# A change to a kernel

A Trainium2 kernel in raw Bass. Each change is traced through the code before it is run; then its result is given, and at the end why.

## The inputs

From the reference program:

~~~python
kernel_name = 'mk_prb_d2_jaxref_r8_5e99e5'
~~~

The reference program's inputs, by name, type and shape:

~~~text
L0_attn_x: float32 [8, 1024, 128]
L0_attn_g1: float32 [128]
L0_attn_b1: float32 [128]
L0_attn_Wqkv_a: float32 [128, 384]
L0_attn_bqkv_a: float32 [384]
L0_attn_Wp_a: float32 [128, 128]
L0_attn_bp_a: float32 [128]
L0_attn_Wqkv_s: float32 [128, 384]
L0_attn_bqkv_s: float32 [384]
L0_attn_Wo_s: float32 [128, 128]
L0_attn_bo_s: float32 [128]
L0_attn_Wo: float32 [128, 128]
L0_attn_bo: float32 [128]
L0_attn_gm: float32 [128]
L0_attn_bm: float32 [128]
L0_attn_W1: float32 [128, 512]
L0_attn_b1m: float32 [512]
L0_attn_W2: float32 [512, 128]
L0_attn_b2m: float32 [128]
L0_ffn_router_w: float32 [128, 8]
L0_ffn_router_b: float32 [8]
L0_ffn_w1: float32 [8, 128, 256]
L0_ffn_b1: float32 [8, 256]
L0_ffn_w2: float32 [8, 256, 128]
L0_ffn_b2: float32 [8, 128]
L1_attn_Wg_w: float32 [128, 128]
L1_attn_Wg_b: float32 [128]
L1_attn_Wr_w: float32 [128, 128]
L1_attn_Wr_b: float32 [128]
L1_attn_Wk_w: float32 [128, 128]
L1_attn_Wk_b: float32 [128]
L1_attn_Wv_w: float32 [128, 128]
L1_attn_Wv_b: float32 [128]
L1_attn_Wo_w: float32 [128, 128]
L1_attn_Wo_b: float32 [128]
L1_attn_mg: float32 [128]
L1_attn_mr: float32 [128]
L1_attn_mk: float32 [128]
L1_attn_mv: float32 [128]
L1_attn_w: float32 [16, 8]
L1_attn_u: float32 [16, 8]
L1_ffn_router_w: float32 [8, 128]
L1_ffn_w1: float32 [8, 128, 512]
L1_ffn_w2: float32 [8, 512, 128]
~~~

## The kernel

This version passes the check below. Parts that the changes do not touch are left out, as marked.

~~~python
from contextlib import ExitStack
import concourse.bass as bass
from concourse import mybir
ALU = mybir.AluOpType
ACT = mybir.ActivationFunctionType
F32 = mybir.dt.float32
BF16 = mybir.dt.bfloat16
U32 = mybir.dt.uint32
I32 = mybir.dt.int32
AX_X = mybir.AxisListType.X
P = 128
GT = 4
GC = GT * P
# ... lines 14 to 16 left out
ARENA = 18880
REG = 16384
def build(nc, I, out):
    B, L, D = I["L0_attn_x"].shape
    H = I["L1_attn_w"].shape[0]
    E = D // H
    TILES = B * L // P
    NG = TILES // GT
    EX = I["L0_ffn_w1"].shape[0]
    F0 = I["L0_ffn_w1"].shape[2]
    F1 = I["L1_ffn_w1"].shape[2]
    FM = I["L0_attn_W1"].shape[1]
    C0, C1, CM = F0 // P, F1 // P, FM // P
# ... lines 30 to 36 left out
    NT = 2 * TILES + EX
    XR = 8
    assert NT % XR == 0 and REG >= B * L + P * EX
    hT_d = nc.dram_tensor("hT_d", [NG, P, GC], F32, kind="Internal").ap()
    xs_d = [nc.dram_tensor(f"xs_d{i}", [EX * REG, D], F32, kind="Internal").ap() for i in range(2)]
# ... lines 42 to 44 left out
    with ExitStack() as ctx:
        def sb(name, shape, dt=F32):
            return ctx.enter_context(nc.sbuf_tensor(name, shape, dt))
        def sem(name):
            return ctx.enter_context(nc.semaphore(name))
        X = sb("X", [P, TILES, D])
# ... lines 51 to 54 left out
        cum = [sb(f"cum{i}", [P, (1 + i) * GT + 1, EX]) for i in range(2)]
        prod = sb("prod", [P, 2, 2 * GT, EX])
        dtmp = sb("dtmp", [P, 2, 2 * GT])
        ones = sb("ones", [P, P])
        ebase = sb("ebase", [P, EX])
# ... lines 60 to 84 left out
        fb1 = sb("fb1", [P, EX, C0])
# ... lines 86 to 97 left out
        big = [sb(f"big{i}", [P, H * GC // 2]) for i in range(4)]
# ... lines 99 to 118 left out
        arena = sb("arena", [P, ARENA])
        used = [0]
        def carve(*shape, dt=F32):
            n = 1
            for d in shape:
                n *= d
            w = n if dt == F32 else (n + 1) // 2
            a = arena[:, used[0]:used[0] + w]
            used[0] += w
            assert used[0] <= ARENA, used[0]
            if dt != F32:
                a = a.bitcast(dt)
            if len(shape) == 2:
                a = a.rearrange("p (a b) -> p a b", a=shape[0])
            if len(shape) == 3:
                a = a.rearrange("p (a b c) -> p a b c", a=shape[0], b=shape[1])
            return a
# ... lines 136 to 144 left out
        used[0] = 0
# ... lines 146 to 171 left out
        used[0] = 0
        xT = carve(L + 4)
        DF = carve(2, GC)
        MX = [big[2][:, i * 4 * GC:(i + 1) * 4 * GC].rearrange("p (c t) -> p c t", c=4) for i in range(2)]
        YN = [[big[3][:, (2 * i + q) * GC:(2 * i + q + 1) * GC].rearrange("p (j f) -> p j f", j=GT) for q in range(2)] for i in range(2)]
# ... lines 177 to 180 left out
        WK = carve(GC)
        RW = carve(GC)
        SQ = carve(GC)
# ... lines 184 to 210 stand in the diff
        assert used[0] <= ARENA, used
        ring = [ctx.enter_context(nc.psum_tensor(f"ring{i}", [P, 2, GC], F32)) for i in range(2)]
        psA = ctx.enter_context(nc.psum_tensor("psA", [P, GT, P], F32))
        psL = ctx.enter_context(nc.psum_tensor("psL", [P, GT, P], F32))
        psT = ctx.enter_context(nc.psum_tensor("psT", [P, GT, P], F32))
        psY = ctx.enter_context(nc.psum_tensor("psY", [P, GC], F32))
        SETUP = 5
        N_CONSTS = 43
        START = 64
        counters = []
        def counter(name):
            counters.append(sem(name))
            return counters[-1]
        class S:
            dturn = counter("dturn")
            dfree = counter("dfree")
            aturn = counter("aturn")
            afree = counter("afree")
# ... lines 229 to 234 left out
            hn = counter("hn")
# ... lines 236 to 266 left out
            ols = counter("ols")
# ... lines 268 to 301 left out
            facc = counter("facc")
            fact = counter("fact")
            fdown = counter("fdown")
            fup = counter("fup")
            rank = [counter("rank0"), counter("rank1")]
            dread = counter("dread")
            cum = [counter("cum0"), counter("cum1")]
            dest = [counter("dest0"), counter("dest1")]
# ... lines 310 to 315 stand in the diff
            tbl = counter("tbl")
            tab = counter("tab")
            ytab = counter("ytab")
            gath = [sem(f"gath{i}") for i in range(4)]
            comb = counter("comb")
            xs = [counter(f"xs{i}") for i in range(8)]
            ys = [counter("ys0"), counter("ys1")]
            xtp = counter("xtp")
            xt = counter("xt")
            wu = counter("wu")
            wd = counter("wd")
            mup = counter("mup")
            mact = counter("mact")
            mdn = counter("mdn")
            my = counter("my")
            hT_out = [counter("hT_out0"), counter("hT_out1")]
            sent = [counter("sent0"), counter("sent1")]
            fx = [counter("fx0"), counter("fx1")]
# ... lines 334 to 346 left out
            waits_alone = sem("waits_alone")
            ffnw = [sem("ffnw0"), sem("ffnw1")]
        def h_e(ap):
            return ap.rearrange("p (h e) -> p h e", e=E)
        N2 = NG // 2
# ... lines 352 to 358 left out
        def first(t):
# ... lines 360 to 372 left out
        dturn, aturn = {}, {}
        for g in PERIODS:
            for j in range(GT):
                for q in range(8):
# ... lines 377 to 383 left out
                    if 0 <= t - 1 < TILES and q in (4, 6):
                        dturn["lo"[q // 2 - 2], t - 1] = len(dturn)
                    if preps(g):
                        if at == (0, 7) or at == (1, 1):
                            aturn["p", n, j] = len(aturn)
                        if at >= (1, 3) and at <= (1, 6):
                            aturn["p", n, q - 1] = len(aturn)
                        if at == (1, 2) or at >= (1, 7) and at <= (2, 2):
                            dturn["p", n, 8 * j + q - 10] = len(dturn)
                        if at == (3, 0):
# ... lines 394 to 399 stand in the diff
        W1 = big[3][:, EX * DW:EX * DW + FM].rearrange("p (c f) -> p c f", c=CM)
# ... lines 401 to 430 stand in the diff
                    m = T.matmul(ring[i][:, c, :], W1[:, 2 * i + c, :], fx[par], start=True, stop=True)
                m.then_inc(S.fup, 1)
            def down(g, par):
                pe.wait_ge(S.fact, 4 * g + 4 + START)
                pe.wait_ge(S.facc, g - 1 + START)
                for j in range(GT):
                    for c in range(CM):
                        T.matmul(psO[par][:, j, :], HS[par][:, c, j * P:(j + 1) * P], W2[:, c, :], start=(c == 0), stop=False)
                    m = T.matmul(psO[par][:, j, :], ones_row[:, :], b2m_row[:, :], start=False, stop=True)
                m.then_inc(S.fdown, 1)
# ... lines 441 to 453 left out
        def mlp_act(act):
            V = nc.scalar
            with act.Fori(0, N2) as b:
                for par in range(2):
                    g = 2 * b + par
                    act.wait_ge(S.fdown, g - 1 + START)
                    for i in range(2):
                        act.wait_ge(S.fup, 2 * g + i + 1 + START)
                        for c in range(2):
                            V.activation(HS[par][:, 2 * i + c, :], ring[i][:, c, :], ACT.Gelu, bias=b1m[:, 2 * i + c:2 * i + c + 1])\
                                .then_inc(S.fact, 1)
# ... lines 465 to 476 stand in the diff
            base = (tiles + 1) * n + START
            c = cum[layer]
            if layer == 0 and n > 0:
                pool.wait_ge(S.dturn, dturn["r", n - 1] + 1 + START)
            if layer == 1:
                pool.wait_ge(S.rank[1], n + START)
            pool.sem_inc(S.waits_alone, 1)
            V.tensor_copy(c[:, 0, :], c[:, tiles, :]).then_inc(S.cum[layer], 1)
            pool.wait_ge(S.rt1 if layer else S.rt0, osum_at)
            pool.sem_inc(S.waits_alone, 1)
# ... lines 487 to 496 left out
        def destinations(dve, layer, n, o, read):
            V = nc.vector
            tiles = (1 + layer) * GT
            base = 4 * n + START
# ... lines 501 to 505 left out
        def destinations_end(dve, layer, n):
            V = nc.vector
            tiles = (1 + layer) * GT
            base = 4 * n + START
# ... lines 510 to 517 left out
        def scatter(pool, layer, n, slot, src):
# ... lines 519 to 521 left out
            for k in range(2):
                for j in range(tiles):
                    nc.gpsimd.indirect_dma_start(out=xs_d[layer][:, :],
                                                 out_offset=bass.IndirectOffsetOnAxis(ap=didx[layer][slot][:, k, j:j + 1], axis=0),
                                                 in_=src(j), in_offset=None).then_inc(S.scat[layer][slot], 16)
        def clear_ends(pool, layer):
            pool.wait_ge(S.zero, 2 * layer + 2 + START)
            pool.sem_inc(S.waits_alone, 1)
            for e in range(EX):
                nc.gpsimd.indirect_dma_start(out=xs_d[layer][:, :], out_offset=bass.IndirectOffsetOnAxis(ap=zidx[:, e:e + 1], axis=0),
                                             in_=prod[:, :, :, :].rearrange("p a b c -> p (a b c)"), in_offset=None).then_inc(S.zeros, 16)
        def totals(pe, layer, bank):
            T = nc.tensor
            n = (NG, B)[layer]
# ... lines 536 to 587 stand in the diff
                sp.wait_ge(S.scat[layer][q], 16 * TILES)
# ... lines 589 to 609 stand in the diff
        def moe_pool(pool, layer):
            V = nc.gpsimd
            first = NT * layer
# ... lines 613 to 630 stand in the diff
            early(0, 0, 0)
            early(1, 1, 0)
            middle(0, 0)
# ... lines 634 to 647 stand in the diff
            first = NT * layer
            chunks = CH[layer]
            def turn(i, s, k):
                pe.wait_ge(S.xs[s], 16 * (NT // XR * layer + k + 1) + START)
                pe.wait_ge(S.xt, first + i - 1 + START)
                T.transpose(ring[1][:, s % 2, 0:P], XB[:, s, :], ident[:, :]).then_inc(S.xtp, 1)
            def up(i, s):
                pe.wait_ge(S.xt, first + i + 1 + START)
# ... lines 656 to 689 stand in the diff
            def features(i, s, k):
                dve.wait_ge(S.xtp, first + i + 1 + START)
                dve.wait_ge(S.mup, first + i - 1 + START)
                V.tensor_copy(XTm[s % 2], ring[1][:, s % 2, 0:P]).then_inc(S.xt, 1)
            def result(i, s, k):
                dve.wait_ge(S.mdn, first + i + 1 + START)
# ... lines 696 to 702 stand in the diff
                pass
            moe_steps(dve, features, nothing, result)
# ... lines 705 to 716 stand in the diff
            for k in range(2):
                if k == 1:
                    dve.wait_ge(S.comb, 8 * (NG * layer + n) + 4 + START)
                for j in range(GT):
                    t = GT * n + j
                    V.scalar_tensor_tensor(out=X[:, t, :], in0=src[:, k, j, :], scalar=wk[layer][:, t, k:k + 1], in1=X[:, t, :],
                                           op0=ALU.mult, op1=ALU.add).then_inc(S.comb, 1)
        def tail_sp(sp):
            for n in range(NG):
                sp.wait_ge(S.comb, 8 * (NG + n + 1) + START)
                sp.sem_inc(S.waits_alone, 1)
                sp.dma_start(out_d[n], X[:, n * GT:(n + 1) * GT, :]).then_inc(S.out, 16)
            sp.wait_ge(S.out, 16 * NG)
        def tail_pool(pool):
# ... lines 731 to 743 stand in the diff
        def mixer_order(prologue, batch):
# ... lines 745 to 750 stand in the diff
                pool.wait_ge(S.lnc, 12 * n + 8 + START)
                pool.sem_inc(S.waits_alone, 1)
                V.tensor_scalar(rstd, mv[:, :, 1], EPS, 1.0, ALU.add, ALU.mult).then_inc(S.lnc_rstd, 1)
                pool.wait_ge(S.lnc_rstd, 2 * n + 1 + START)
                pool.sem_inc(S.waits_alone, 1)
                V.tensor_tensor(rstd, rstd, half[:, :], ALU.pow).then_inc(S.lnc_rstd, 1)
            def differences(b):
                pool.wait_ge(S.xT, 2 * b + 2 + START)
                pool.sem_inc(S.waits_alone, 1)
                pool.wait_ge(S.xT0, b + 1 + START)
                pool.sem_inc(S.waits_alone, 1)
                for q in range(2):
                    V.tensor_tensor(DF[:, q, :], xT[:, 1 + q * GC:1 + (q + 1) * GC], xT[:, q * GC:(q + 1) * GC], ALU.subtract)\
                        .then_inc(S.diff, 1)
            def gate(n, q):
                pool.wait_ge(S.cs, n + 1 + START)
                pool.sem_inc(S.waits_alone, 1)
                pool.wait_ge(S.rs, n + 2 - q + START)
                pool.sem_inc(S.waits_alone, 1)
# ... lines 770 to 802 stand in the diff
        def mixer_act(act):
            V = nc.scalar
            def features(n, q):
# ... lines 806 to 808 left out
                if q == 1:
                    act.wait_ge(S.xT, n + 1 + START)
                    V.activation(xT[:, 0:1], xT[:, L:L + 1], ACT.Copy).then_inc(S.xT0, 1)
# ... lines 812 to 844 left out
                V.activation(RS, RS, ACT.Exp, scale=-0.5).then_inc(S.rs, 2)
            mixer_order(prologue, batch)
# ... lines 847 to 853 stand in the diff
                    V.bn_stats(st6[:, j, :], X[:, bass.ds(n * GT + j, 1), :].rearrange("p a d -> p (a d)")).then_inc(S.lnc, 1)
                dve.wait_ge(S.lnc, 12 * n + 4 + START)
                dve.sem_inc(S.waits_alone, 1)
# ... lines 857 to 896 left out
            def add(n):
                dve.wait_ge(S.mo, n + 1 + START)
                xg = X[:, bass.ds(n * GT, GT), :]
# ... lines 900 to 906 left out
            def batch(b, follows, more):
# ... lines 908 to 928 left out
                destinations(dve, 1, b, psY[:, 160:160 + 2 * GT * EX], S.dread)
                dve.wait_ge(S.dread, b + 1 + START)
                destinations_end(dve, 1, b)
                centred(n + 1, 1)
# ... lines 933 to 939 stand in the diff
            T = nc.tensor
            def features(n, q):
# ... lines 942 to 984 left out
            def batch(b, follows, more):
# ... lines 986 to 998 left out
                rank_of(pe, 1, b, psY[:, 160:160 + 2 * GT * EX]).then_inc(S.rank[1], 1)
                centre(n + 1)
                if more:
                    router(n + 2, 0, b + 1)
# ... lines 1003 to 1048 stand in the diff
            pass
        def state_of(t):
            b, r = divmod(t, 2 * GT)
# ... lines 1052 to 1055 left out
        def _(sp):
            def load(dst, src, scattered=False):
                sp.dma_start(dst, src, allow_slow_non_contiguous=scattered).then_inc(S.loaded, 16)
                n_load[0] += 16
# ... lines 1060 to 1092 left out
            def stack(n, pair):
                s, par = n % 3, n % 2
# ... lines 1095 to 1103 left out
                row = 0
# ... lines 1105 to 1121 left out
            def hidden_store(n):
                sp.wait_ge(S.hT, n + 1 + START)
                sp.dma_start(hT_d[n], hT).then_inc(S.hT_out[n % 2], 16)
            def first_weights():
                sp.wait_ge(S.aturn, aturn["s", TILES - GT, 7] + 1 + START)
                sp.dma_start(w_up[0][:, :, 0:F0], I["L0_ffn_w1"].rearrange("e d f -> d e f")).then_inc(S.ffnw[0], 16)
                for c in range(C0):
# ... lines 1129 to 1136 stand in the diff
                    sp.dma_start(X[:, n * GT:(n + 1) * GT, :], xr_d[n]).then_inc(S.xload, 16)
            tokens(0)
            for g in PERIODS:
                if g > 0:
                    residual_load(g - 1)
                if g + 3 < NG:
# ... lines 1143 to 1148 stand in the diff
                    stack(g + 2, 0)
                if g == NG - 1:
                    residuals(0, NG - 2)
# ... lines 1152 to 1157 left out
            residuals(NG - 2, NG)
            sp_rest(sp)
        @block.gpsimd
        def _(pool):
            V = nc.gpsimd
            done = 0
# ... lines 1164 to 1211 left out
            def norm(n):
                base = 6 * n + START
# ... lines 1214 to 1284 left out
            def dispatch(n, i):
# ... lines 1286 to 1290 left out
                nc.gpsimd.indirect_dma_start(out=xs_d[0][:, :], out_offset=bass.IndirectOffsetOnAxis(ap=didx[0][n % 2][:, k, j:j + 1], axis=0),
                                             in_=XN[n % 4][:, j, :], in_offset=None).then_inc(S.scat[0][n % 2], 16)
            def select(t, q):
                w = PB[q % 4]
                pool.wait_ge(S.afree, aturn["s", t, q] + 1 + START)
                if first(t):
                    own = w.rearrange("p a b c -> p (a b c)")[:, 0:2 * P].rearrange("p (a c) -> p a c", a=2)
                else:
                    own = w[:, :, 1, :]
                    V.affine_select(out=w[:, :, 0, :], in_=w[:, :, 0, :], compare_op=ALU.is_gt, fill=0.0, base=0, pattern=[[0, 2], [-1, P]],
# ... lines 1301 to 1306 stand in the diff
                    t = GT * g + j
                    for q in range(8):
                        at = j, q
                        if attends(g) and q % 2 == 0 and q > 0:
# ... lines 1311 to 1316 stand in the diff
                            if at == (0, 3):
                                norm(n)
# ... lines 1319 to 1358 left out
        def _(act):
# ... lines 1360 to 1377 left out
            def bank(*key):
                act.wait_ge(S.aturn, aturn[key] + 1 + START)
                return ring[1][:, aturn[key] % 2, :]
# ... lines 1381 to 1489 left out
        def route_start(eng, steps, read, read_at, n, logits, layer):
            V = nc.vector
            tiles = (1 + layer) * GT
            base = (13 + 2 * tiles) * n + START
# ... lines 1494 to 1499 left out
        def route_sum(eng, steps, exps, n, layer):
            V = nc.vector
            tiles = (1 + layer) * GT
            base = (13 + 2 * tiles) * n + START
# ... lines 1504 to 1510 left out
        def route_top(eng, steps, n, layer):
            V = nc.vector
            tiles = (1 + layer) * GT
            base = (13 + 2 * tiles) * n + START
# ... lines 1515 to 1552 left out
        def _(dve):
# ... lines 1554 to 1580 left out
            def bank(*key):
                dve.wait_ge(S.dturn, dturn[key] + 1 + START)
                return ring[0][:, dturn[key] % 2, :]
# ... lines 1584 to 1684 left out
            for g in PERIODS:
                n = g + 2
                for j in range(GT):
                    t = GT * g + j
                    for q in range(8):
# ... lines 1690 to 1710 left out
                        if preps(g):
# ... lines 1712 to 1740 left out
                                route_weights(dve, S.rt0, n, 0)
                            if at == (3, 0):
# ... lines 1743 to 1748 stand in the diff
            T = nc.tensor
            pe.wait_ge(S.loaded, n_load[0])
            pe.wait_ge(S.consts, N_CONSTS)
            for i in range(8):
                m = T.transpose(ring[i // 4][:, 0, :].rearrange("p (a b) -> p a b", a=GT)[:, i % 4, :], wsq[:, i, :], ident[:, :])
            m.then_inc(S.wT, 1)
            T.transpose(psY[:, 0:EX], rw1r[:, :], ident[0:EX, 0:EX])
# ... lines 1756 to 1770 left out
            def dbank(*key):
                pe.wait_ge(S.dfree, dturn[key] - 1 + START)
                return ring[0][:, dturn[key] % 2, :]
# ... lines 1774 to 1931 left out
            for g in PERIODS:
                n = g + 2
                for j in range(GT):
                    t = GT * g + j
                    for q in range(8):
# ... lines 1937 to 1968 left out
                        if preps(g):
# ... lines 1970 to 1978 left out
                                token_major(n, 8 * j + q - 15)
                            if at == (3, 0):
# ... lines 1981 to 1986 stand in the diff
    import numpy as _np
    import concourse.bacc as _bacc
# ... lines 1989 to 1991 left out
    arrays, I = {}, {}
    for name in inputs:
        a = _np.ascontiguousarray(inputs[name])
        arrays[f"in_{name}_dram"] = a
        I[name] = nc.dram_tensor(f"in_{name}_dram", a.shape, _mybir.dt.from_np(a.dtype), kind="ExternalInput").ap()
# ... lines 1997 to 2001 left out
~~~

## The check

Each version is built for the chip and then run in the instruction-level simulator with its race detector on. The run must end, and the outputs must be finite and agree with the reference within bounds. A version can fail by a data race, a semaphore race, a deadlock, NaN or inf, wrong values, a read of memory that it has not written, or a refusal by the build. The simulator fills memory that was never written with NaN and refuses most reads of bytes that still belong to an earlier tile.

## Change 1, to the kernel above

~~~diff
--- before.py
+++ after.py
@@ -184,27 +184,29 @@
         CS = carve(2, GC)
         RS = carve(2, GC)
         OT = carve(2, GC)
-        GB = [carve(2, GT, P) for _ in range(2)]
+        GB = [half_[:, i * 2 * GC:(i + 1) * 2 * GC].rearrange("p (k j f) -> p k j f", k=2, j=GT)
+              for half_, i in ((big[2], 0), (big[2], 1), (big[2], 2), (big[2], 3), (big[3], 2), (big[3], 3))]
         GL = [big[3][:, i * 2 * GC:(i + 1) * 2 * GC].rearrange("p (k j f) -> p k j f", k=2, j=GT) for i in range(4)]
         XB = DF.rearrange("p q (a t) -> p (q a) t", t=P)
         XTm = [carve(P) for _ in range(2)]
         HM = [carve(GC) for _ in range(2)]
-        WBU = [carve(GC) for _ in range(2)]
-        WBD = [carve(GC) for _ in range(2)]
+        WBU = [carve(GC) for _ in range(4)]
+        WBD = [carve(GC) for _ in range(4)]
         YB = [carve(2, P) for _ in range(2)]
-        i128 = carve(NT)
-        eidf = carve(NT)
-        xoff = carve(NT)
-        ttmp = carve(NT)
-        tab = carve(2 * NT).bitcast(I32).rearrange("p (a n) -> p a n", a=2)
-        ti = carve(EX).bitcast(I32)
-        szf = carve(EX)
-        last = carve(1)
-        gap = carve(EX)
-        cend = carve(EX)
-        yacc = carve(2, TILES)
-        ytmp = carve(2, TILES)
-        ytab = [carve(2 * TILES).bitcast(U32).rearrange("p (k t) -> p k t", k=2) for _ in range(2)]
+        def tables_at(place):
+            used[0] = place
+            a = {k: carve(NT) for k in ("i128", "eidf", "xoff", "ttmp")}
+            a["tab"] = carve(2 * NT).bitcast(I32).rearrange("p (a n) -> p a n", a=2)
+            a["ti"] = carve(EX).bitcast(I32)
+            a.update({k: carve(EX) for k in ("szf", "gap", "cend")})
+            a["last"] = carve(1)
+            a.update({k: carve(2, TILES) for k in ("yacc", "ytmp")})
+            a["ytab"] = carve(2 * TILES).bitcast(U32).rearrange("p (k t) -> p k t", k=2)
+            return a
+        TB = [tables_at(L + 4 + 12 * GC), tables_at(used[0])]
+        MERGED = 3 * NG // 4
+        used[0] = ARENA - 2 * (TILES - GT * MERGED)
+        LATE = carve(2 * (TILES - GT * MERGED)).bitcast(U32).rearrange("p (k t) -> p k t", k=2)
         used[0] = L + 4 + 2 * GC
         fx = [carve(GC) for _ in range(2)]
         HS = [carve(4, GC) for _ in range(2)]
@@ -310,6 +312,9 @@
             scat = [[sem("scat00"), sem("scat01")], [sem("scat10"), sem("scat11")]]
             scattered = counter("scattered")
             total = counter("total")
+            tsize = counter("tsize")
+            fbias = sem("fbias")
+            ffnm = sem("ffnm")
             tabi = counter("tabi")
             zero = counter("zero")
             zeros = sem("zeros")
@@ -394,6 +399,8 @@
                             dturn["r", n] = len(dturn)
                     if maxes(g) and at == (3, 5):
                         aturn["m", g + 1] = len(aturn)
+                    if g == NG - 1 and at == (2, 0):
+                        dturn["z", 0] = len(dturn)
         UW, DW = F0 + C0, F0 + D
         w_up = [big[2][:, 0:EX * UW].rearrange("p (e f) -> p e f", e=EX), big[0][:, :].rearrange("p (e f) -> p e f", e=EX)]
         w_dn = [big[3][:, 0:EX * DW].rearrange("p (e f) -> p e f", e=EX), big[1][:, :].rearrange("p (e f) -> p e f", e=EX)]
@@ -401,30 +408,31 @@
         W2 = big[3][:, EX * DW + FM:EX * DW + 2 * FM].rearrange("p (c d) -> p c d", c=CM)
         psO = [psA, psL]
         CH = [C0, C1]
-        def mlp_sp(sp):
+        def mlp_load(sp, g, par):
+            sp.wait_ge(S.fup, 2 * (g - 1) + START)
+            sp.sem_inc(S.waits_alone, 1)
+            sp.dma_start(fx[par], hT_d[g]).then_inc(S.fx[par], 16)
+        def mlp_first(sp):
             for q in range(2):
                 sp.wait_ge(S.hT_out[q], 16 * N2 + START)
                 sp.sem_inc(S.waits_alone, 1)
                 sp.wait_ge(S.scat[0][q], 16 * TILES)
                 sp.sem_inc(S.waits_alone, 1)
-            def load(g, par):
-                sp.wait_ge(S.fup, 2 * (g - 1) + START)
-                sp.sem_inc(S.waits_alone, 1)
-                sp.dma_start(fx[par], hT_d[g]).then_inc(S.fx[par], 16)
-            load(0, 0)
-            load(1, 1)
+            mlp_load(sp, 0, 0)
+            mlp_load(sp, 1, 1)
+        def mlp_sp(sp):
             sp.dma_start(w_up[1], I["L1_ffn_w1"].rearrange("e d f -> d e f")).then_inc(S.ffnw[1], 16)
             sp.dma_start(w_dn[1].rearrange("p e (c d) -> p e c d", c=C1), I["L1_ffn_w2"].rearrange("e (c f) d -> f e c d", c=C1))\
                 .then_inc(S.ffnw[1], 16)
             with sp.Fori(1, N2) as b:
-                load(2 * b, 0)
-                load(2 * b + 1, 1)
+                mlp_load(sp, 2 * b, 0)
+                mlp_load(sp, 2 * b + 1, 1)
         def mlp_pe(pe):
             T = nc.tensor
-            pe.wait_ge(S.dfree, len(dturn) + START)
-            pe.wait_ge(S.afree, len(aturn) + START)
-            pe.wait_ge(S.ols, TILES + START)
-            pe.wait_ge(S.ffnw[0], 96)
+            pe.wait_ge(S.mact, 2 * NT + START)
+            pe.wait_ge(S.xt, NT + START)
+            pe.wait_ge(S.my, NT + START)
+            pe.wait_ge(S.ffnm, 32)
             def up(g, par, i):
                 pe.wait_ge(S.fact, 2 * (2 * g + i - 1) + START)
                 for c in range(2):
@@ -465,12 +473,14 @@
         def mlp_dve(dve):
             V = nc.vector
             dve.wait_ge(S.xload, 16 * NG + START)
-            with dve.Fori(0, N2) as b:
-                for par in range(2):
-                    g = 2 * b + par
-                    dve.wait_ge(S.fdown, g + 1 + START)
-                    xg = X[:, bass.ds(g * GT, GT), :]
-                    V.tensor_tensor(xg, psO[par][:, :, :], xg, ALU.add).then_inc(S.facc, 1)
+            for g in range(NG):
+                dve.wait_ge(S.fdown, g + 1 + START)
+                xg = X[:, g * GT:(g + 1) * GT, :]
+                V.tensor_tensor(xg, psO[g % 2][:, :, :], xg, ALU.add).then_inc(S.facc, 1)
+                for n in range(MERGED * g // NG, MERGED * (g + 1) // NG):
+                    dve.wait_ge(S.facc, n + 1 + START)
+                    combine(dve, 0, n, gathered(n), n % 4, n // 4 + 1)
+            dve.wait_ge(S.facc, NG + START)
         def cumulate(pool, layer, n, osum_at):
             V = nc.gpsimd
             tiles = (1 + layer) * GT
@@ -536,52 +546,69 @@
             tiles = (1 + layer) * GT
             pe.wait_ge(S.cum[layer], (tiles + 1) * n + START)
             pe.wait_ge(S.dest[layer], 4 * n + START)
-            T.matmul(bank[:, 0:EX], ones[:, :], cum[layer][:, tiles, :], start=True, stop=True).then_inc(S.total, 1)
-        TBL = 45
-        def tables(dve, layer, bank):
+            return T.matmul(bank[:, 0:EX], ones[:, :], cum[layer][:, tiles, :], start=True, stop=True)
+        TBL = 44
+        def tables_start(dve, layer, bank, read):
             V = nc.vector
-            at = [START + layer * TBL]
-            def step(m, sem=None):
-                m.then_inc(S.tbl, 1)
-                at[0] += 1
-            def done():
-                dve.wait_ge(S.tbl, at[0])
-            dve.wait_ge(S.total, layer + 1 + START)
+            a, at = TB[layer], START + layer * TBL
             V.memset(prod[:, :, :, :], 0.0).then_inc(S.zero, 1)
             V.tensor_scalar(zidx[:, :], bank[:, 0:EX], pcol[:, 0:1], None, ALU.add).then_inc(S.zero, 1)
-            step(V.tensor_scalar(last, bank[:, EX - 1:EX], 1.0, None, ALU.add))
-            step(V.scalar_tensor_tensor(out=ti, in0=bank[:, 0:EX], scalar=float(P - 1), in1=ebase[:, :], op0=ALU.add, op1=ALU.subtract))
-            done()
-            step(V.tensor_scalar(ti, ti, 7, 7, ALU.logical_shift_right, ALU.logical_shift_left))
-            done()
-            step(V.tensor_copy(szf, ti))
-            done()
-            step(V.tensor_tensor_scan(cend, ones[:, 0:EX], szf, 0.0, ALU.mult, ALU.add))
-            step(V.tensor_scalar(gap, szf, -1.0, float(REG), ALU.mult, ALU.add))
-            step(V.memset(eidf, 0.0))
-            step(V.tensor_copy(xoff, i128))
-            done()
-            for e in range(EX - 1):
-                step(V.tensor_scalar(ttmp, i128, cend[:, e:e + 1], gap[:, e:e + 1], ALU.is_ge, ALU.mult))
-                step(V.scalar_tensor_tensor(out=eidf, in0=i128, scalar=cend[:, e:e + 1], in1=eidf, op0=ALU.is_ge, op1=ALU.add))
-                done()
-                step(V.tensor_tensor(xoff, xoff, ttmp, ALU.add))
-                done()
-            step(V.tensor_scalar(tab[:, 0, :], xoff, last, None, ALU.min))
-            V.tensor_copy(tab[:, 1, :], eidf).then_inc(S.tab, 1)
-            done()
-            step(V.tensor_copy(yacc, dt[layer][:, :, :]))
-            done()
-            for e in range(1, EX):
-                step(V.scalar_tensor_tensor(out=ytmp, in0=dt[layer][:, :, :], scalar=float(e * REG),
-                                            in1=gap[:, e - 1:e].unsqueeze(2).to_broadcast([P, 2, TILES]), op0=ALU.is_ge, op1=ALU.mult))
-                done()
-                step(V.tensor_tensor(yacc, yacc, ytmp, ALU.subtract))
-                done()
-            V.tensor_copy(ytab[layer][:, :, :], yacc).then_inc(S.ytab, 1)
-            assert at[0] == START + (layer + 1) * TBL, at
-        def moe_sp(sp, layer):
-            first = NT * layer
+            V.tensor_scalar(a["last"], bank[:, EX - 1:EX], 1.0, None, ALU.add).then_inc(S.tbl, 1)
+            V.scalar_tensor_tensor(out=a["ti"], in0=bank[:, 0:EX], scalar=float(P - 1), in1=ebase[:, :], op0=ALU.add, op1=ALU.subtract)\
+                .then_inc(read, 1)
+            V.tensor_copy(a["xoff"], a["i128"]).then_inc(S.tbl, 1)
+            V.memset(a["eidf"], 0.0).then_inc(S.tbl, 1)
+        def tables_sizes(dve, layer):
+            V = nc.vector
+            a, at = TB[layer], START + layer * TBL + 3
+            V.tensor_scalar(a["ti"], a["ti"], 7, 7, ALU.logical_shift_right, ALU.logical_shift_left).then_inc(S.tbl, 1)
+            dve.wait_ge(S.tbl, at + 1)
+            V.tensor_copy(a["szf"], a["ti"]).then_inc(S.tbl, 1)
+            dve.wait_ge(S.tbl, at + 2)
+            V.tensor_tensor_scan(a["cend"], ones[:, 0:EX], a["szf"], 0.0, ALU.mult, ALU.add).then_inc(S.tbl, 1)
+            V.tensor_scalar(a["gap"], a["szf"], -1.0, float(REG), ALU.mult, ALU.add).then_inc(S.tbl, 1)
+        def tables_expert(dve, layer, e):
+            V = nc.vector
+            a, at = TB[layer], START + layer * TBL + 7 + 3 * e
+            dve.wait_ge(S.tbl, at)
+            V.tensor_scalar(a["ttmp"], a["i128"], a["cend"][:, e:e + 1], a["gap"][:, e:e + 1], ALU.is_ge, ALU.mult).then_inc(S.tbl, 1)
+            V.scalar_tensor_tensor(out=a["eidf"], in0=a["i128"], scalar=a["cend"][:, e:e + 1], in1=a["eidf"], op0=ALU.is_ge, op1=ALU.add)\
+                .then_inc(S.tbl, 1)
+            dve.wait_ge(S.tbl, at + 1)
+            V.tensor_tensor(a["xoff"], a["xoff"], a["ttmp"], ALU.add).then_inc(S.tbl, 1)
+        def tables_end(dve, layer):
+            V = nc.vector
+            a, at = TB[layer], START + layer * TBL + 28
+            dve.wait_ge(S.tbl, at)
+            V.tensor_scalar(a["tab"][:, 0, :], a["xoff"], a["last"], None, ALU.min).then_inc(S.tbl, 1)
+            V.tensor_copy(a["tab"][:, 1, :], a["eidf"]).then_inc(S.tab, 1)
+            V.tensor_copy(a["yacc"], dt[layer][:, :, :]).then_inc(S.tbl, 1)
+        def tables_rows(dve, layer, e):
+            V = nc.vector
+            a, at = TB[layer], START + layer * TBL + 30 + 2 * (e - 1)
+            dve.wait_ge(S.tbl, at)
+            V.scalar_tensor_tensor(out=a["ytmp"], in0=dt[layer][:, :, :], scalar=float(e * REG),
+                                   in1=a["gap"][:, e - 1:e].unsqueeze(2).to_broadcast([P, 2, TILES]), op0=ALU.is_ge, op1=ALU.mult)\
+                .then_inc(S.tbl, 1)
+            dve.wait_ge(S.tbl, at + 1)
+            V.tensor_tensor(a["yacc"], a["yacc"], a["ytmp"], ALU.subtract).then_inc(S.tbl, 1)
+            if e == EX - 1:
+                dve.wait_ge(S.tbl, at + 2)
+                V.tensor_copy(a["ytab"], a["yacc"]).then_inc(S.ytab, 1)
+                if layer == 0:
+                    V.tensor_copy(LATE, a["yacc"][:, :, GT * MERGED:TILES]).then_inc(S.ytab, 1)
+        def row_numbers(pool, layer):
+            V = nc.gpsimd
+            a = TB[layer]
+            V.iota(a["ttmp"].bitcast(I32), pattern=[[P, NT]], base=0, channel_multiplier=0).then_inc(S.tabi, 1)
+            pool.wait_ge(S.tabi, 2 * layer + 1 + START)
+            V.tensor_copy(a["i128"], a["ttmp"].bitcast(I32)).then_inc(S.tabi, 1)
+        def moe_load(sp, layer, i, s):
+            sp.wait_ge(S.xtp, NT * layer + i - XR + 1 + START)
+            sp.sem_inc(S.waits_alone, 1)
+            row = sp.value_load(TB[layer]["tab"][0:1, 0, bass.ds(i, 1)], min_val=0, max_val=EX * REG - P)
+            sp.dma_start(XB[:, s, :], xs_d[layer][bass.ds(row, P), :]).then_inc(S.xs[s], 16)
+        def moe_first(sp, layer):
             sp.wait_ge(S.tab, layer + 1 + START)
             sp.sem_inc(S.waits_alone, 1)
             for q in range(2):
@@ -589,21 +616,18 @@
                 sp.sem_inc(S.waits_alone, 1)
             sp.wait_ge(S.zeros, 16 * EX * (layer + 1))
             sp.sem_inc(S.waits_alone, 1)
-            def load(i, s):
-                sp.wait_ge(S.xtp, first + i - XR + 1 + START)
-                sp.sem_inc(S.waits_alone, 1)
-                row = sp.value_load(tab[0:1, 0, bass.ds(i, 1)], min_val=0, max_val=EX * REG - P)
-                sp.dma_start(XB[:, s, :], xs_d[layer][bass.ds(row, P), :]).then_inc(S.xs[s], 16)
+            for s in range(XR):
+                moe_load(sp, layer, s, s)
+        def moe_sp(sp, layer):
+            first = NT * layer
             def store(i, s):
                 sp.wait_ge(S.my, first + i + 2 + START)
                 sp.sem_inc(S.waits_alone, 1)
                 sp.dma_start(ys_d[layer].rearrange("(t p) d -> p t d", p=P)[:, bass.ds(i, 2), :], YB[s]).then_inc(S.ys[s], 16)
-            for s in range(XR):
-                load(s, s)
             with sp.Fori(0, NT // XR - 1) as k:
                 for s in range(0, XR, 2):
-                    load(XR * k + XR + s, s)
-                    load(XR * k + XR + s + 1, s + 1)
+                    moe_load(sp, layer, XR * k + XR + s, s)
+                    moe_load(sp, layer, XR * k + XR + s + 1, s + 1)
                     store(XR * k + s, s // 2 % 2)
             for s in range(0, XR, 2):
                 store(NT - XR + s, s // 2 % 2)
@@ -613,18 +637,18 @@
             uw, dw = (UW, F1)[layer], (DW, F1)[layer]
             pool.wait_ge(S.tab, layer + 1 + START)
             pool.sem_inc(S.waits_alone, 1)
-            with pool.Fori(0, NT // 2) as k:
-                for s in range(2):
-                    i = 2 * k + s
-                    e = pool.value_load(tab[0:1, 1, bass.ds(i, 1)], min_val=0, max_val=EX - 1)
-                    pool.wait_ge(S.mup, first + i - 1 + START)
+            with pool.Fori(0, NT // 4) as k:
+                for s in range(4):
+                    i = 4 * k + s
+                    e = pool.value_load(TB[layer]["tab"][0:1, 1, bass.ds(i, 1)], min_val=0, max_val=EX - 1)
+                    pool.wait_ge(S.mup, first + i - 3 + START)
                     pool.sem_inc(S.waits_alone, 1)
-                    pool.wait_ge(S.mact, 2 * (first + i - 1) + START)
+                    pool.wait_ge(S.mact, 2 * (first + i - 3) + START)
                     pool.sem_inc(S.waits_alone, 1)
                     V.tensor_copy(WBU[s][:, 0:uw], w_up[layer][:, bass.ds(e, 1), :].rearrange("p a f -> p (a f)")).then_inc(S.wu, 1)
-                    pool.wait_ge(S.mdn, first + i - 1 + START)
+                    pool.wait_ge(S.mdn, first + i - 3 + START)
                     pool.sem_inc(S.waits_alone, 1)
-                    pool.wait_ge(S.my, first + i - 1 + START)
+                    pool.wait_ge(S.my, first + i - 3 + START)
                     pool.sem_inc(S.waits_alone, 1)
                     V.tensor_copy(WBD[s][:, 0:dw], w_dn[layer][:, bass.ds(e, 1), :].rearrange("p a f -> p (a f)")).then_inc(S.wd, 1)
         def moe_steps(eng, early, middle, late):
@@ -634,14 +658,14 @@
             with eng.Fori(0, NT // XR - 1) as k:
                 for s in range(XR):
                     early(XR * k + s + 2, (s + 2) % XR, k + (s + 2) // XR)
-                    middle(XR * k + s + 1, (s + 1) % 2)
+                    middle(XR * k + s + 1, (s + 1) % 4)
                     late(XR * k + s, s, k)
             k = NT // XR - 1
             for s in range(XR):
                 if s + 2 < XR:
                     early(XR * k + s + 2, s + 2, k)
                 if s + 1 < XR:
-                    middle(XR * k + s + 1, (s + 1) % 2)
+                    middle(XR * k + s + 1, (s + 1) % 4)
                 late(XR * k + s, s, k)
         def moe_pe(pe, layer):
             T = nc.tensor
@@ -656,34 +680,35 @@
                 pe.wait_ge(S.wu, first + i + 1 + START)
                 pe.wait_ge(S.mact, 2 * (first + i - 1) + START)
                 for c in range(chunks):
-                    m = T.matmul(ring[0][:, s, c * P:(c + 1) * P], WBU[s][:, c * P:(c + 1) * P], XTm[s], start=True, stop=True)
+                    m = T.matmul(ring[0][:, s % 2, c * P:(c + 1) * P], WBU[s][:, c * P:(c + 1) * P], XTm[s % 2], start=True, stop=True)
                 m.then_inc(S.mup, 1)
             def down(i, s, k):
                 pe.wait_ge(S.mact, 2 * (first + i + 1) + START)
                 pe.wait_ge(S.wd, first + i + 1 + START)
                 pe.wait_ge(S.my, first + i - 1 + START)
                 for c in range(chunks):
-                    m = T.matmul(psO[s % 2][:, 0, :], HM[s % 2][:, c * P:(c + 1) * P], WBD[s % 2][:, c * P:(c + 1) * P],
+                    m = T.matmul(psO[s % 2][:, 0, :], HM[s % 2][:, c * P:(c + 1) * P], WBD[s % 4][:, c * P:(c + 1) * P],
                                  start=(c == 0), stop=(c == chunks - 1))
                 m.then_inc(S.mdn, 1)
             if layer == 0:
-                pe.wait_ge(S.fact, 4 * NG + START)
-                pe.wait_ge(S.facc, NG + START)
+                pe.wait_ge(S.dfree, len(dturn) + START)
+                pe.wait_ge(S.afree, len(aturn) + START)
+                pe.wait_ge(S.ols, TILES + START)
             moe_steps(pe, turn, up, down)
         def moe_act(act, layer):
             V = nc.scalar
             first = NT * layer
-            with act.Fori(0, NT // 2) as k:
-                for s in range(2):
-                    i = 2 * k + s
+            with act.Fori(0, NT // 4) as k:
+                for s in range(4):
+                    i = 4 * k + s
                     act.wait_ge(S.mup, first + i + 1 + START)
                     act.wait_ge(S.mdn, first + i - 1 + START)
                     if layer == 0:
                         for c in range(C0):
-                            V.activation(HM[s][:, c * P:(c + 1) * P], ring[0][:, s, c * P:(c + 1) * P], ACT.Relu,
+                            V.activation(HM[s % 2][:, c * P:(c + 1) * P], ring[0][:, s % 2, c * P:(c + 1) * P], ACT.Relu,
                                          bias=WBU[s][:, F0 + c:F0 + c + 1]).then_inc(S.mact, 1)
                     else:
-                        V.activation(HM[s], ring[0][:, s, :], ACT.Gelu).then_inc(S.mact, 2)
+                        V.activation(HM[s % 2], ring[0][:, s % 2, :], ACT.Gelu).then_inc(S.mact, 2)
         def moe_dve(dve, layer):
             V = nc.vector
             first = NT * layer
@@ -696,7 +721,7 @@
                 dve.wait_ge(S.ys[s // 2 % 2], 16 * (NT // 4 * layer + 2 * k + s // 4) + START)
                 y = YB[s // 2 % 2][:, s % 2, :]
                 if layer == 0:
-                    V.tensor_tensor(y, psO[s % 2][:, 0, :], WBD[s % 2][:, F0:F0 + D], ALU.add).then_inc(S.my, 1)
+                    V.tensor_tensor(y, psO[s % 2][:, 0, :], WBD[s % 4][:, F0:F0 + D], ALU.add).then_inc(S.my, 1)
                 else:
                     V.tensor_copy(y, psO[s % 2][:, 0, :]).then_inc(S.my, 1)
             def nothing(i, s):
@@ -705,12 +730,16 @@
         def gather(pool, layer, n, dst, slot, released):
             pool.wait_ge(S.comb, released)
             pool.sem_inc(S.waits_alone, 1)
+            late = layer == 0 and n >= MERGED
+            rows, skip = (LATE, GT * MERGED) if late else (TB[layer]["ytab"], 0)
             for k in range(2):
                 for j in range(GT):
                     t = GT * n + j
                     nc.gpsimd.indirect_dma_start(out=dst[:, k, j, :], out_offset=None, in_=ys_d[layer][:, :],
-                                                 in_offset=bass.IndirectOffsetOnAxis(ap=ytab[layer][:, k, t:t + 1], axis=0))\
+                                                 in_offset=bass.IndirectOffsetOnAxis(ap=rows[:, k, t - skip:t - skip + 1], axis=0))\
                         .then_inc(S.gath[slot], 16)
+        def gathered(n):
+            return GB[n % 4] if n < MERGED else GB[4 + n % 2]
         def combine(dve, layer, n, src, slot, count):
             V = nc.vector
             dve.wait_ge(S.gath[slot], 128 * count)
@@ -731,13 +760,13 @@
             for q in range(2):
                 pool.wait_ge(S.ys[q], 16 * (NT // 2) + START)
                 pool.sem_inc(S.waits_alone, 1)
-            pool.wait_ge(S.ytab, 2 + START)
+            pool.wait_ge(S.ytab, 3 + START)
             pool.sem_inc(S.waits_alone, 1)
             for n in range(NG):
                 gather(pool, 1, n, GL[n % 4], n % 4, 8 * (NG + n - 3) + START)
         def tail_dve(dve):
             for n in range(NG):
-                combine(dve, 1, n, GL[n % 4], n % 4, (8 if n % 4 < 2 else 0) + n // 4 + 1)
+                combine(dve, 1, n, GL[n % 4], n % 4, NG // 4 + n // 4 + 1)
         psAf = psA[:, :, :].rearrange("p a b -> p (a b)")
         psLf = psL[:, :, :].rearrange("p a b -> p (a b)")
         psTf = psT[:, :, :].rearrange("p a b -> p (a b)")
@@ -745,6 +774,19 @@
             prologue()
             for b in range(B):
                 batch(b, b > 0, b < B - 1)
+        def fetch(pool, n):
+            if n >= MERGED:
+                pool.wait_ge(S.fdown, NG + START)
+                pool.sem_inc(S.waits_alone, 1)
+            gather(pool, 0, n, gathered(n), n % 4, 8 * (n - (1 if n >= MERGED else 3)) + START)
+        def gather_pool(pool):
+            for q in range(2):
+                pool.wait_ge(S.ys[q], 16 * (NT // 4) + START)
+                pool.sem_inc(S.waits_alone, 1)
+            pool.wait_ge(S.ytab, 2 + START)
+            pool.sem_inc(S.waits_alone, 1)
+            for n in range(MERGED):
+                fetch(pool, n)
         def mixer_pool(pool):
             V = nc.gpsimd
             def rstd_of(n):
@@ -770,33 +812,24 @@
                 pool.wait_ge(S.mo, n - 1 + START)
                 pool.sem_inc(S.waits_alone, 1)
                 V.tensor_tensor(OT[:, q, :], CS[:, q, :], RS[:, q, :], ALU.mult).then_inc(S.ot, 1)
-            def fetch(n):
-                gather(pool, 0, n, GB[n % 2], n % 2, 8 * (n - 1) + START)
             def prologue():
-                for q in range(2):
-                    pool.wait_ge(S.ys[q], 16 * (NT // 4) + START)
-                    pool.sem_inc(S.waits_alone, 1)
-                pool.wait_ge(S.ytab, 1 + START)
-                pool.sem_inc(S.waits_alone, 1)
-                for n in range(2):
-                    fetch(n)
                 for n in range(2):
                     rstd_of(n)
-                    fetch(n + 2)
                 differences(0)
+                row_numbers(pool, 1)
             def batch(b, follows, more):
                 n = 2 * b
                 if more:
                     rstd_of(n + 2)
-                    if n + 4 < NG:
-                        fetch(n + 4)
                 cumulate(pool, 1, b, 29 * b + 25 + START)
                 if more:
                     rstd_of(n + 3)
                     differences(b + 1)
                 gate(n, 0)
-                if n + 5 < NG:
-                    fetch(n + 5)
+                if b in (0, B - 3):
+                    late = MERGED + 2 * (b > 0)
+                    fetch(pool, late)
+                    fetch(pool, late + 1)
                 scatter(pool, 1, b, b % 2, lambda j: YN[b % 2][j // GT][:, j % GT, :])
                 gate(n + 1, 1)
             mixer_order(prologue, batch)
@@ -847,7 +880,8 @@
         def mixer_dve(dve):
             V = nc.vector
             def merge(n):
-                combine(dve, 0, n, GB[n % 2], n % 2, n // 2 + 1)
+                if n >= MERGED:
+                    combine(dve, 0, n, gathered(n), n % 4, n // 4 + 1)
             def norm_stats(n):
                 dve.wait_ge(S.comb, 8 * n + 8 + START)
                 for j in range(GT):
@@ -933,7 +967,16 @@
                 if more:
                     mix(n + 2, 0)
             mixer_order(prologue, batch)
-            tables(dve, 1, psY)
+            dve.wait_ge(S.total, 1 + START)
+            dve.wait_ge(S.tabi, 4 + START)
+            tables_start(dve, 1, psY, S.tsize)
+            dve.wait_ge(S.tsize, 1 + START)
+            tables_sizes(dve, 1)
+            for e in range(EX - 1):
+                tables_expert(dve, 1, e)
+            tables_end(dve, 1)
+            for e in range(1, EX):
+                tables_rows(dve, 1, e)
             add(2 * B - 2)
             add(2 * B - 1)
         def mixer_pe(pe):
@@ -1003,46 +1046,38 @@
                     router(n + 3, 1, b + 1)
                 variance(n + 1)
             mixer_order(prologue, batch)
-            totals(pe, 1, psY)
+            totals(pe, 1, psY).then_inc(S.total, 1)
             output(2 * B - 2, 0, False)
             output(2 * B - 1, 1, False)
         def sp_rest(sp):
+            mlp_first(sp)
+            moe_sp(sp, 0)
             mlp_sp(sp)
-            moe_sp(sp, 0)
+            moe_first(sp, 1)
             moe_sp(sp, 1)
             tail_sp(sp)
         def pool_rest(pool):
-            V = nc.gpsimd
-            pool.wait_ge(S.ffnw[0], 64)
-            V.tensor_copy(w_up[0][:, :, F0:F0 + C0], fb1[:, :, :]).then_inc(S.tabi, 1)
-            pool.wait_ge(S.hn, 4 * NG + START)
-            V.iota(ttmp.bitcast(I32), pattern=[[P, NT]], base=0, channel_multiplier=0).then_inc(S.tabi, 1)
-            pool.wait_ge(S.tabi, 2 + START)
-            V.tensor_copy(i128, ttmp.bitcast(I32)).then_inc(S.tabi, 1)
-            clear_ends(pool, 0)
             moe_pool(pool, 0)
+            gather_pool(pool)
             mixer_pool(pool)
             clear_ends(pool, 1)
             pool.wait_ge(S.ffnw[1], 32)
             moe_pool(pool, 1)
             tail_pool(pool)
         def act_rest(act):
+            moe_act(act, 0)
             mlp_act(act)
-            moe_act(act, 0)
             mixer_act(act)
             moe_act(act, 1)
         def dve_rest(dve):
-            dve.wait_ge(S.tabi, 3 + START)
-            tables(dve, 0, psY)
+            moe_dve(dve, 0)
             mlp_dve(dve)
-            moe_dve(dve, 0)
             mixer_dve(dve)
             moe_dve(dve, 1)
             tail_dve(dve)
         def pe_rest(pe):
-            totals(pe, 0, psY)
+            moe_pe(pe, 0)
             mlp_pe(pe)
-            moe_pe(pe, 0)
             mixer_pe(pe)
             moe_pe(pe, 1)
         def nothing(*group):
@@ -1129,8 +1164,8 @@
                     sp.dma_start(w_dn[0][:, :, c * D:(c + 1) * D], I["L0_ffn_w2"][:, c * P:(c + 1) * P, :].rearrange("e f d -> f e d"))\
                         .then_inc(S.ffnw[0], 16)
                 sp.dma_start(w_dn[0][:, :, F0:F0 + D], I["L0_ffn_b2"].partition_broadcast(P)).then_inc(S.ffnw[0], 16)
-                sp.dma_start(W1, I["L0_attn_W1"].rearrange("d (c f) -> d c f", c=CM)).then_inc(S.ffnw[0], 16)
-                sp.dma_start(W2, I["L0_attn_W2"].rearrange("(c f) d -> f c d", c=CM)).then_inc(S.ffnw[0], 16)
+                sp.dma_start(W1, I["L0_attn_W1"].rearrange("d (c f) -> d c f", c=CM)).then_inc(S.ffnm, 16)
+                sp.dma_start(W2, I["L0_attn_W2"].rearrange("(c f) d -> f c d", c=CM)).then_inc(S.ffnm, 16)
             def residuals(a, b):
                 sp.wait_ge(S.xres_out, 16 * b + START)
                 for n in range(a, b):
@@ -1143,6 +1178,8 @@
                     tokens(g + 3)
                 if g == NG - 1:
                     first_weights()
+                if g == NG:
+                    moe_first(sp, 0)
                 if g > 0:
                     residual_store(g - 1)
                 if preps(g):
@@ -1301,6 +1338,9 @@
                                     channel_multiplier=1).then_inc(S.selb, 1)
                 V.affine_select(out=own, in_=own, compare_op=ALU.is_ge, fill=0.0, base=0, pattern=[[0, 2], [1, P]],
                                 channel_multiplier=-1).then_inc(S.selp, 1)
+            def expert_biases():
+                pool.wait_ge(S.ffnw[0], 64)
+                V.tensor_copy(w_up[0][:, :, F0:F0 + C0], fb1[:, :, :]).then_inc(S.fbias, 1)
             for g in PERIODS:
                 n = g + 2
                 for j in range(GT):
@@ -1311,6 +1351,12 @@
                             select(t, q - 1)
                         if 0 <= t - 1 < TILES and q == 0:
                             select(t - 1, 7)
+                        if g == NG - 1 and at == (0, 1):
+                            row_numbers(pool, 0)
+                        if g == NG - 1 and at == (2, 5):
+                            clear_ends(pool, 0)
+                        if g == NG and at == (0, 1):
+                            expert_biases()
                         if 0 <= n - 1 < NG and j < 2 and q % 2 == 1:
                             dispatch(n - 1, 4 * j + q // 2)
                         if preps(g):
@@ -1743,6 +1789,18 @@
                                 dispatch(n)
                         if maxes(g) and at == (3, 3):
                             max_rows(g + 1)
+                        if g == NG - 1 and at == (2, 0):
+                            dve.wait_ge(S.tabi, 2 + START)
+                            tables_start(dve, 0, bank("z", 0), S.dfree)
+                        if g == NG - 1 and at == (2, 1):
+                            dve.wait_ge(S.dfree, dturn["z", 0] + 1 + START)
+                            tables_sizes(dve, 0)
+                        if g == NG - 1 and at >= (2, 1) and at <= (2, 7):
+                            tables_expert(dve, 0, q - 1)
+                        if g == NG - 1 and at == (3, 0):
+                            tables_end(dve, 0)
+                        if g == NG - 1 and at >= (3, 1):
+                            tables_rows(dve, 0, q)
             dve_rest(dve)
         @block.tensor
         def _(pe):
@@ -1981,6 +2039,8 @@
                                 ranks(n)
                         if maxes(g) and at == (3, 5):
                             minus_rows(g + 1)
+                        if g == NG - 1 and at == (2, 0):
+                            totals(pe, 0, dbank("z", 0)).then_inc(S.dturn, 1)
             pe_rest(pe)
 _OUTS = [((8, 1024, 128), 'float32')]
 def kernel(**inputs):
~~~

### Trace

1. The hunks, in order.
 - Arena: GB becomes views of big[2] (four) and big[3] (two). WBU and WBD go from 2 to 4 slots. The tables become TB[0], TB[1] through `tables_at`. MERGED and LATE are new.
 - Semaphores tsize, fbias, ffnm; a new dturn key "z".
 - mlp_sp splits; W1/W2 loads move to ffnm; mlp_pe waits on the MoE's ends.
 - mlp_dve unrolls and combines groups 0..11.
 - `tables` splits into start, sizes, expert, end and rows, with TBL 44 (was 45).
 - MoE weight copies run four slots deep; HM, ring and XTm stay two deep.
 - gather uses LATE or TB's ytab; gath slots become n % 4.
 - Layer 0's tables, clears and first loads move into phase 1's last periods; the MoE of layer 0 now precedes the MLP.
 - Layer 1's row numbers move into the mixer's prologue.

2. Sizes. The output (8, 1024, 128) gives TILES = 64 and NG = 16, with L = 2*GC = 1024. TBL's new offsets 7 + 3e up to 28 mean EX - 1 = 7, so EX = 8 and NT = 136. NT divides by 8 and by 4, so `Fori(0, NT // 4)` makes 34 trips. MERGED = 12.

3. Does S.tbl add up? Start gives 3, sizes 4 (7), seven experts 3 each (28), end 2 (30), seven row pairs 14 (44). This matches TBL = 44; the old 45 lost one because the `ti` write moved to `read`. S.ytab: layer 0 gives 2, layer 1 gives 1, matched by waits 2 and 3. S.tabi: 2 per layer, matched by waits 2 and 4. Closed.

4. Do four weight slots stay safe? At i = 4, slot 0 is rewritten after mup ≥ 4+1-3... precisely `first + i - 3` = 2 beyond the layer's start at i = 5, slot 1, meaning items 0 and 1 are finished. At i = 4 it is 1, so item 0 is finished. mact 2*(i-3) covers the bias reads and my covers the WBD bias reads. Closed.

5. Gathers. n = 0..11 go to GB[n % 4] over big[2]; n = 4 waits comb ≥ 8, group 0 merged. In mlp_dve, g = 1 merges n = 0 and g = 15 merges n = 11, each after facc n + 1. Late groups 12, 13 go to GB[4], GB[5] (big[3], columns 2048 to 4096) after fdown ≥ 16, so W1 and W2 (3072 to 4096) are finished with. Groups 14, 15 wait comb ≥ 104 and 112, after 12 and 13 were merged. gath slot counts reach 4 per slot in layer 0, and the tail starts at NG//4 + 1 = 5. YN lies in columns 0 to 2048. No cycle appears: the gathers depend on comb, and mlp_dve's combines on earlier gathers. Closed.

6. Where does each table lie? One table takes 4*136 + 272 + 8 + 24 + 1 + 256 + 128 = 1233 words. `TB = [tables_at(L + 4 + 12 * GC), tables_at(used[0])]`: Python evaluates the list left to right, and the first call sets `used[0] = place`. TB[0] is therefore words 7172 to 8405 (HS ends at 1028 + 12*512 = 7172). The second argument is read after that call, so TB[1] is words 8405 to 9638, directly behind TB[0], and not behind YB.

7. Is that range free of named buffers? Before WK come xT (1028) and DF (1024); lines 177 to 180 are left out, so let them move the offset by u. WK starts at 2052 + u; WK, RW, SQ take 1536; CS, RS, OT 3072, ending at 6660 + u. Then XTm 256, HM 1024, WBU 2048, WBD 2048, YB 512, ending at 12548 + u.

 The bound on u comes from the passing version: its carves to YB are also 12548 + u (GB's 2048 in place of the extra weight slots), and its tables add 1361, so 13909 + u ≤ 18880 and u ≤ 4971. WK then starts at 7023 at the latest, and YB ends at 12548 at the earliest with u ≥ 0. Even an offset set back to zero would leave YB's end at 10496. So words 8405 to 9638 lie inside WK..YB for every possible u. The hidden lines decide which buffers are hit, not whether any is.

8. Could the overlap be between dead and live times? TB[1]'s i128 is written in the mixer's prologue: `differences(0)` then `row_numbers(pool, 1)`. The other fields are written by DVE at the mixer's end, and `tab` is read throughout the MoE of layer 1 by sp and pool, with `ytab` read in the tail. So TB[1] must stay clear of the mixer's buffers and of the second MoE's buffers alike. WK to OT are placed in the mixer's list (CS, RS and OT are seen used in `gate`), and XTm to YB are used by the MoE. No part of WK..YB is free for both.

9. Follow it by case.
 - For TB[0] itself to clear XTm in the first MoE, 8405 ≤ 6660 + u, u ≥ 1745. At u = 2048, for instance, OT is 7684 to 8708, XTm 8708 to 8964, HM 8964 to 9988. TB[1]'s i128 (8405 to 8541) and most of eidf (8541 to 8677) lie in OT[1], with the remaining tables in OT, XTm and HM.
 - Pool's `V.tensor_tensor(OT[:, q, :], ...)` with q = 1 writes over i128 in every batch. At the end DVE runs `V.tensor_copy(a["xoff"], a["i128"])` and `V.memset(a["eidf"], 0.0)` before `add(2 * B - 2)`. DVE's waits are total, which follows cum and dest, and tabi 4. The last `gate(n + 1, 1)` comes after the final scatter's issue on Pool, and neither cum, dest nor tabi covers it.
 - PE's `output(2 * B - 1, 1, False)` follows totals and belongs to the OT path, so the DVE memset also meets OT's last use with no wait shown between them.
 - With a larger u the range can fall over CS, RS and OT, which ACT and Pool use with the same loose ends: Pool's final gate can read CS[:, 1] or RS[:, 1] while DVE writes tables there. With a smaller u it falls in HM or WBU, written by ACT or Pool during the second MoE while sp's `value_load` reads tab.

10. Is an engine order enough? The engines run in parallel and synchronise only by semaphores, as the Trainium skill's page "Trainium Architecture — The Big Picture" states. Pool's tabi increment precedes its later OT writes, so it cannot order them against DVE's table accesses. The suspicion is not closed by any printed line.

11. Remaining places. "z" takes a bank of ring[0]: PE's dbank waits for dfree, and the `ti` read gives dfree one increment after zidx and last have read the bank on the same queue. XB's early load and TB[0] inside phase 1 rest on hidden phase 1 carves and are not judged.

12. Weighing: the counts and gather slots hold. The certain fault is TB[1]'s placement. It overlays live mixer or MoE buffers for every value of the hidden offset, and the accesses come from different engines with no semaphore between them. Wrong row numbers would follow too, but unordered accesses to shared SBUF words should be reported first. The forecast is a data race.

Verdict before the run: it fails with a data race (chance of passing: 8 in 100).

### Result

The version failed with a data race.

~~~text
RaceCondition: Single-core race (core 0)
WRITE(arena) without proper synchronization with prior op WRITE(arena) which is Activation instruction #1457, but this WRITE is only synchronized with Activation instructions through #1456.
Prior Instruction I-9805 : ACT Activation wait:S[ot]>=78 out=[dt.float32@arena_set+8708:[[18880, 128], [1, 512]]] in=[dt.float32@psL_set:[[512, 128], [1, 512]], dt.float32@eps_col_set:[[1, 128], [1, 1]], 1, 0] func=ActivationFunctionType.Ln  update:S[lnv]++1
Current Instruction I-16523 : DVE TensorCopy out=[dt.float32@arena_set+8677:[[18880, 128], [1, 136]]] in=[dt.float32@arena_set+8405:[[18880, 128], [1, 136]]]  update:S[tbl]++1
~~~

## Trying a fix

Steps 6 to 9 found this: TB[1] starts at word 8405, so DVE's copy reads i128 there and writes xoff at 8677, across ACT's unsynchronised Ln result at 8708. The repair must read YB's end before `tables_at` resets `used[0]`, as only there is TB[1] clear.

~~~diff
--- before.py
+++ after.py
@@ -204,5 +204,5 @@
             a["ytab"] = carve(2 * TILES).bitcast(U32).rearrange("p (k t) -> p k t", k=2)
             return a
-        TB = [tables_at(L + 4 + 12 * GC), tables_at(used[0])]
+        TB = [tables_at(place) for place in (L + 4 + 12 * GC, used[0])]
         MERGED = 3 * NG // 4
         used[0] = ARENA - 2 * (TILES - GT * MERGED)
~~~

The tuple is built before either call, so TB[1] starts at YB's end, 12548 + u. With u at most 4971 its 1233 words end by 18752, below LATE at 18848. TB[0] and LATE do not move. The remaining risk is a second fault behind the first, in layer 1's tables, MoE or tail, most of which the run had not reached; the printed counts there agree, so a pass is likely. Chance of passing: 87 in 100.

The patched version passed the check.

The pass confirms that placing TB[1] behind YB removes the race, and no later fault shows in the simulator; the patched version was not run on a chip. The patch cures the fault by moving storage: it adds no wait and gives up no part of the change. "only there is TB[1] clear" is too strong, since any start from YB's end up to word 17615 keeps its 1233 words below LATE at 18848.

## Why change 1 failed

The deciding rules are Python's left-to-right evaluation of a list display, borne out by the read at word 8405 in the message, and the Trainium skill's overview, by which engines synchronise only through semaphores. Before the change the tables were carved straight after YB, so no mixer or MoE buffer shared their words. The overlap is a fault on a chip too: live mixer words and table words overwrite each other (not run).

The trace in hindsight. Step 6 decided it, and step 7's bound on u recounts correctly (18880 - 13909 = 4971), so the conclusion did not need the left-out lines.

Step 9 is false in one detail: "most of eidf (8541 to 8677)" lies in OT[1]; at u = 2048 OT[1] runs 8196 to 8708, so all of it does. Its sample u = 2048 was a guess that the result does not bear out: 8708 would then begin XTm, while the message shows an ACT `Ln` writing there. Its larger-u case is likely the real one, though it named Pool's final gate instead of ACT's `Ln`. The patched version's pass answers the gather and count checks for the simulator.

To carry over. When a list display calls a function that resets a shared allocation cursor and a later element reads that cursor, work out its value after the earlier call, then compare the resulting word ranges with every buffer alive at the same time, whichever engine uses it.
